# A change to a kernel

A Trainium2 kernel in raw Bass. Each change is traced through the code before it is run; then its result is given, and at the end why.

## The inputs

From the reference program:

~~~python
kernel_name = 'mk_flamingo_gated_d1_seqx_r4_68bb3c'
~~~

The reference program's inputs, by name, type and shape:

~~~text
x: float32 [16, 112, 512]
ctx_512: float32 [16, 375, 128]
g_xattn: float32 [1]
g_ffn: float32 [1]
L0_xattn_Wq: float32 [2048, 512]
L0_xattn_w_kc_q: float32 [16, 128, 384]
L0_xattn_w_kc_kv: float32 [16, 128, 128]
L0_xattn_W_qr: float32 [16, 384, 64]
L0_xattn_W_kr: float32 [16, 128, 64]
L0_xattn_Wo: float32 [512, 2048]
L0_ffn_gate_w: float32 [64, 512]
L0_ffn_gu_w: float32 [64, 256, 512]
L0_ffn_dp_w: float32 [64, 512, 128]
L0_ffn_sh_gate_w: float32 [128, 512]
L0_ffn_sh_up_w: float32 [128, 512]
L0_ffn_sh_down_w: float32 [512, 128]
L0_ffn_sh_gate1_w: float32 [1, 512]
~~~

## The kernel

This version passes the check below. Parts that the changes do not touch are left out, as marked.

~~~python
from contextlib import ExitStack
import numpy as np
import concourse.bass as bass
from concourse import mybir
F32 = mybir.dt.float32
F32R = mybir.dt.float32r
I32 = mybir.dt.int32
U32 = mybir.dt.uint32
ALU = mybir.AluOpType
ACT = mybir.ActivationFunctionType
AX_X = mybir.AxisListType.X
B, S, C = 16, 112, 512
L, D = 375, 128
H, K, Q, R = 16, 128, 384, 64
E, I, TOP = 64, 128, 8
EPS = 1e-5
P = 128
CJ = C // P
QC = 3
QW = Q // QC
QH = Q // 2
PERM = np.concatenate([np.arange(QW), QH + np.arange(QW), np.arange(QW, QH), QH + np.arange(QW, QH)])
LJ, LP = 3, L // 3
GB = 4
NG = B // GB
GT = GB * S
ROWS = H * S
RT = ROWS // P
TR = 96
MT = 3
CAP = TR * MT
ROUNDS = -(-(B * S - CAP) // TR)
STATIC = E * CAP
ENTRIES = STATIC + E * ROUNDS * TR
RING = 4
ROUND = 1.5 * 2 ** 23
def rope_tables(length, dim):
    inv = (1.0 / np.float32(10000.0) ** (np.arange(0, dim, 2, dtype=np.float32) / np.float32(dim))).astype(np.float32)
    f = (np.arange(length, dtype=np.float32)[:, None] * inv[None, :]).astype(np.float32)
    sin = np.repeat(np.sin(f), 2, axis=-1).astype(np.float32)
    cos = np.repeat(np.cos(f), 2, axis=-1).astype(np.float32)
    return sin, cos
def shape_constants():
    sq, cq = rope_tables(S, Q)
    sk, ck = rope_tables(L, D)
    sr = np.concatenate([-sq[:, :QH], sq[:, QH:]], axis=1)
    skn = np.concatenate([-sk[:, :D // 2], sk[:, D // 2:]], axis=1)
    cq, sr = cq[:, PERM], sr[:, PERM]
    sr[:, 2 * QW:] = np.concatenate([sr[:, -QW // 2:], sr[:, 2 * QW:-QW // 2]], axis=1)
    qt = lambda a: np.ascontiguousarray(a.T.reshape(QC, QW, S).transpose(1, 0, 2))
    lt = lambda a: np.ascontiguousarray(a.reshape(LJ, LP, D).transpose(1, 0, 2))
    tri = np.triu(np.ones((S, S), np.float32), 1)
    return {
        "c_cos_q": qt(cq), "c_sin_q": qt(sr), "c_cos_k": lt(ck), "c_sin_k": lt(skn),
        "c_ident": np.eye(P, dtype=np.float32),
        "c_before": tri,
        "c_ones": np.ones((S, P), np.float32),
        "c_expert": np.tile(np.arange(E, dtype=np.float32), (S, 1)),
        "c_token": np.ascontiguousarray(np.arange(B * S, dtype=np.float32).reshape(B, S).T),
        "c_minus_half": np.full((P, 1), -0.5, np.float32),
        "c_table": np.stack([B * S + np.arange(ENTRIES, dtype=np.float32) % CAP,
                             np.zeros(ENTRIES, np.float32)], axis=1),
        "c_expert_entries": np.tile(np.arange(E, dtype=np.float32) * CAP, (S, 1)),
        "c_expert_behind": np.tile(STATIC - CAP + np.arange(E, dtype=np.float32) * (ROUNDS * TR - CAP), (S, 1)),
        "c_pad_rows": np.zeros((CAP, C), np.float32),
    }
NQ = NG * H
NBK = -(-RT // 4)
TB = 4
TURN_LAG, ATTEND_LAG = 4, 2
ALL_LAGS = TURN_LAG + ATTEND_LAG + 1
HALF = GB // 2 * RT + ALL_LAGS
PASSES = [tuple(range(g * GB, (g + 1) * GB)) for g in range(NG - 1)] + [(B - 4, B - 3), (B - 2, B - 1)]
STEPS = ("norm", "turn", "router", "choose", "rank", "place", "shared", "scatter low", "scatter high")
SLOTS = (0, 1, 3, 4, 6, 7, 8, 9, 11)
NR = 24
R_LOGIT, R_VALUE, R_SHARED, R_MASK, R_SHIFT, R_RANKED, R_POS = 1, 2, 3, 7, 9, 15, 21
NF, NO, NX, NW, NV, NP = 6, 4, 8, 2, 4, 4
NE = 3
NXG = RING * CAP // P
NY = 2 * MT
GT_P, GT_R = STATIC // P, STATIC // TR
def between(g, slot):
    if g == 0:
        return []
    return [(step, (g - 1) * GB + i) for i in range(GB) for at, step in zip(SLOTS, STEPS) if 8 * i + at == slot]
LATE = {HALF + 2 + n * 3 // 2: (STEPS[n % len(STEPS)], B - GB + n // len(STEPS)) for n in range(2 * len(STEPS))}
B1, B2 = B - 2, B - 1
END = ([(s, B1, 6) for s in STEPS[:3]] + [(s, B2, 5) for s in STEPS[:2]] + [(s, B1, 6) for s in STEPS[3:7]]
       + [("router in", B2, 5)] + [(s, B1, 6) for s in STEPS[7:]] + [("router out", B2, 5)]
       + [(s, B2, 5) for s in STEPS[3:]])
ROPES = 7
def rope_done(m):
    return ROPES * (m // QC) + (2, 4, 7)[m % QC]
def scaled_by(n):
    if n % 2 == 0:
        return "act"
    g, t = n // (GB * RT), n % (GB * RT) + 2
    return "dve" if g == NG - 1 and HALF <= t else "pool"
SCALED = {}
for _n in range(B * RT):
    SCALED[_n] = scaled_by(_n), sum(scaled_by(m) == scaled_by(_n) for m in range(_n + 1))
def block_end(blk):
    return min(TB * blk + TB - 1, RT - 1)
def attend_at(t):
    i = t - TURN_LAG - ATTEND_LAG
    if not 0 <= i < GB * RT:
        return None
    b, tile = divmod(i, RT)
    return (b, tile // TB) if tile % TB == TB - 1 or tile == RT - 1 else None
def first_tile(x):
    return -(-x * CAP // P)
def tiles_for(x):
    return range(first_tile(x), first_tile(x + 1))
def build(nc, a, out):
    with ExitStack() as ctx:
        def kept(name, shape, dt=F32):
            return ctx.enter_context(nc.sbuf_tensor(name, shape, dt))
        def sem(name):
            return ctx.enter_context(nc.semaphore(name))
        bank = [ctx.enter_context(nc.psum_tensor(f"bank{i}", [P, 512], F32)) for i in range(8)]
        m_dram = nc.dram_tensor("m_dram", [H, QW, QC * D], F32).ap()
        wq_dram = nc.dram_tensor("wq_dram", [H, 2, P, CJ, K], F32).ap()
        wcq_dram = nc.dram_tensor("wcq_dram", [H, 2, K, Q], F32).ap()
        v_dram = nc.dram_tensor("v_dram", [H, D, C], F32).ap()
        xn2_dram = nc.dram_tensor("xn2_dram", [B * S + CAP, C], F32).ap()
        table = nc.dram_tensor("table", [ENTRIES, 2], F32).ap()
        cos_q = kept("cos_q", [QW, QC, S])
        sin_q = kept("sin_q", [QW, QC, S])
        cos_k = kept("cos_k", [LP, LJ, D])
        sin_k = kept("sin_k", [LP, LJ, D])
        ident = kept("ident", [P, P])
        before = kept("before", [S, S])
        ones = kept("ones", [S, P])
        expert = kept("expert", [S, E])
        token = kept("token", [S, B])
# ... lines 137 to 142 left out
        shared_out = kept("shared_out", [I, C])
        count = kept("count", [S, E])
        rounds = kept("rounds", [1, 1], I32)
        att_ctx = ExitStack()
        def sb(name, shape, dt=F32):
            return att_ctx.enter_context(nc.sbuf_tensor(name, shape, dt))
# ... lines 149 to 170 left out
        left = sb("left", [S, E])
        mask = sb("mask", [S, E])
        rank_sb = sb("rank_sb", [S, E])
        behind = sb("behind", [S, E])
# ... lines 175 to 185 left out
        with ExitStack() as turn_ctx:
            def turn_sb(name, shape, dt=F32):
                return turn_ctx.enter_context(nc.sbuf_tensor(name, shape, dt))
# ... lines 189 to 193 left out
        with ExitStack() as fold:
            def fsb(name, shape, dt=F32):
                return fold.enter_context(nc.sbuf_tensor(name, shape, dt))
# ... lines 197 to 201 left out
        q_t = [sb(f"q_t{p}", [D, GB, H, S], F32R) for p in "hl"]
        def q_rows(part, b, at, width):
            return q_t[part][:, b % GB, :, :].rearrange("d h s -> d (h s)")[:, at:at + width]
        att_ctx.close()
        w_gu = [kept(f"w_gu{i}", [P, CJ, 2 * I]) for i in range(NE)]
# ... lines 207 to 251 left out
        s_v_hi, s_v_lo, s_o, s_x2 = sem("s_v_hi"), sem("s_v_lo"), sem("s_o"), sem("s_x2_made")
        s_x2tr, s_x2t, s_sh, s_sh_a, s_route = sem("s_x2tr"), sem("s_x2t"), sem("s_sh"), sem("s_sh_a"), sem("s_route")
        s_xn2_st = sem("s_xn2_st")
        s_base_st = [sem(f"s_base_st{i}") for i in range(NX)]
# ... lines 256 to 269 left out
        def wait_attention_over(eng):
            eng.wait_ge(s_route, NR * B)
            eng.wait_ge(s_tab[0], 16 * TOP * (B // 2))
            eng.wait_ge(s_tab[1], 16 * TOP * (B // 2))
            eng.wait_ge(s_xn2_st, 16 * B)
            for i in range(NX):
                eng.wait_ge(s_base_st[i], 16 * (B // NX))
        def wait_adds_over(eng):
            eng.wait_ge(s_rounds, 5)
            for i in range(NY):
                eng.wait_ge(s_add[i], 16 * (E * MT // NY))
        def take(eng, name, value=1):
            eng.wait_ge(lp[name], value)
            eng.sem_clear(lp[name])
        def behind_loop(eng, body):
            n = eng.value_load(rounds[0:1, 0:1], min_val=0, max_val=ROUNDS)
            with eng.If(n > 0):
                with eng.Fori(0, n) as r:
                    with eng.Fori(0, E) as x:
                        body(eng, r, x)
        def sync(sp):
            sp.dma_start(ident[:], a["c_ident"]).then_inc(s_first, 16)
            sp.dma_start(minus_half[:], a["c_minus_half"]).then_inc(s_first, 16)
            def load_x(b):
                if b >= NX:
                    sp.wait_ge(s_base_st[b % NX], 16 * (b // NX))
                sp.dma_start(x_sb[b % NX][:], a["x"][b * S:(b + 1) * S, :]).then_inc(s_x[b % NX], 16)
            def load_wq(n):
                if n < H:
                    if n >= NW:
                        sp.wait_ge(s_wq_lo, n - NW + 1)
                    sp.dma_start(wq[n % NW][:], a["w_q"][n]).then_inc(s_wq_ld[n % NW], 16)
            def load_wcq(n):
                if n < H:
                    if n >= NW:
                        sp.wait_ge(s_wcq_lo, n - NW + 1)
                    sp.dma_start(wcq[n % NW][:], a["w_cq"][n]).then_inc(s_wcq_ld[n % NW], 16)
            def store_wq(n):
                if n < H:
                    sp.wait_ge(s_wq_hi, n + 1)
                    sp.wait_ge(s_wq_lo, n + 1)
                    for p in range(2):
                        sp.dma_start(wq_dram[n, p], wq_s[n % 2][p][:].bitcast(F32)).then_inc(s_wq_st[n % 2], 16)
            def store_wcq(n):
                if n < H:
                    sp.wait_ge(s_wcq_hi, n + 1)
                    sp.wait_ge(s_wcq_lo, n + 1)
                    for p in range(2):
                        sp.dma_start(wcq_dram[n, p], wcq_s[n % 2][p][:].bitcast(F32)).then_inc(s_wcq_st[n % 2], 16)
            def reload_wq(n):
                if H <= n < NQ:
                    sp.wait_ge(s_qp, n - 1)
                    if n == H:
                        for i in range(2):
                            sp.wait_ge(s_wq_st[i], 32 * H // 2)
                    for p in range(2):
                        sp.dma_start(wq_s[n % 2][p][:].bitcast(F32), wq_dram[n % H, p]).then_inc(s_wq_in[n % 2], 16)
            def reload_wcq(n):
                if H <= n < NQ:
                    sp.wait_ge(s_ql, QC * (n - 1))
                    if n == H:
                        for i in range(2):
                            sp.wait_ge(s_wcq_st[i], 32 * H // 2)
                    for p in range(2):
                        sp.dma_start(wcq_s[n % 2][p][:].bitcast(F32), wcq_dram[n % H, p]).then_inc(s_wcq_in[n % 2], 16)
            def load_mw(n):
                if n < NQ:
                    h = n % H
                    if n >= NW:
                        sp.wait_ge(s_qd, n - NW + 1)
                    sp.wait_ge(s_st[h % NF], 16 * (h // NF + 1))
                    sp.dma_start(m_w[n % NW][:], m_dram[h].rearrange("p (c d) -> p c d", d=D)).then_inc(s_mw_ld[n % NW], 16)
            def load_v(n):
                if n < len(PASSES) * H:
                    slot = H + n % H
                    if n >= NV:
                        sp.wait_ge(s_v_lo, n - NV + 1)
                    sp.wait_ge(s_st[slot % NF], 16 * (slot // NF + 1))
                    sp.dma_start(v_raw[n % NV][:], v_dram[n % H]).then_inc(s_vl[n % NV], 16)
            def load_wo(h):
                if h >= NO:
                    sp.wait_ge(s_fold, H + h - NO + 1)
                sp.dma_start(wo[:, h % NO, :], a["w_o"][h]).then_inc(s_wo[h % NO], 16)
            def load_context(b):
                if b:
                    sp.wait_ge(s_krope, 6 * (b - 1) + 3)
                sp.dma_start(kv_raw[:], a["ctx"][b].rearrange("(j p) d -> p j d", p=LP)).then_inc(s_kv, 16)
            def finish(step, b):
                if step == "norm":
                    sp.wait_ge(s_nm2, b + 1)
                    sp.dma_start(xn2_dram[b * S:(b + 1) * S, :], xn2[:]).then_inc(s_xn2_st, 16)
                if step == "shared":
                    sp.wait_ge(s_route, NR * (b + 1))
                    sp.dma_start(out[b * S:(b + 1) * S, :], x_sb[b % NX][:]).then_inc(s_base_st[b % NX], 16)
            for b in range(GB):
# ... lines 365 to 388 left out
            sp.dma_start(gates[:, 1:2], a["g_ffn"].partition_broadcast(P)).then_inc(s_late, 16)
            for dst, src in ((before, "c_before"), (ones, "c_ones"), (expert, "c_expert"), (token, "c_token"),
                             (expert_entries, "c_expert_entries"), (expert_behind, "c_expert_behind"),
                             (token_w, "token_w"), (shared_out, "shared_out")):
# ... lines 393 to 396 left out
            def passes(p):
                for h in range(H):
                    load_v(p * H + h + NV)
# ... lines 400 to 429 left out
            def load_expert(x):
                if x >= NE:
                    sp.wait_ge(s_ws_v, 2 * (x - NE + 1))
                sp.dma_start(w_gu[x % NE][:], a["w_gu"][x]).then_inc(s_ew[x % NE], 16)
                sp.dma_start(w_dp[x % NE][:], a["w_dp"][x]).then_inc(s_ew[x % NE], 16)
# ... lines 435 to 451 left out
            def body(eng, r, x):
                tile = STATIC // TR + x * ROUNDS + r
                eng.dma_start(w_gu[0][:], a["w_gu"][bass.ds(x, 1)].rearrange("one p j i -> p (one j) i"))\
                   .then_inc(lp["load"], 16)
                eng.dma_start(w_dp[0][:], a["w_dp"][bass.ds(x, 1)].rearrange("one i c -> i (one c)"))\
                   .then_inc(lp["load"], 16)
                eng.dma_start(l_entry[:], table.rearrange("(n m) w -> m n w", m=TR)[:, bass.ds(tile, 1), :]
                              .rearrange("m one w -> m (one w)")).then_inc(lp["load"], 16)
                take(eng, "stored")
            behind_loop(sp, body)
        def tensor(pe):
            def products(out_ap, weights, moving, first, last):
                (wh, wl), (mh, ml) = weights, moving
                pe.matmul(out_ap, wh, mh, start=first, stop=False)
                pe.matmul(out_ap, wh, ml, start=False, stop=False)
                return pe.matmul(out_ap, wl, mh, start=False, stop=last)
            def turn_x(b):
                pe.wait_ge(s_nm1, b + 1)
                if 0 < b < GB:
                    pe.wait_ge(s_xlow, b)
                if b >= GB:
                    pe.wait_ge(s_kt_lo, b - GB + 1)
                    if b % GB == 0 and b > GB:
                        pe.wait_ge(s_route, NR * (b - GB))
                for j in range(CJ):
                    m = pe.transpose(bank[7][:, j * S:(j + 1) * S], xn1[b % 2][:, j * P:(j + 1) * P], ident[0:S, 0:S])
                m.then_inc(s_xt, 1)
            def turn_context(b):
                pe.wait_ge(s_krope, 6 * (b + 1))
                if b == 0:
                    pe.wait_ge(s_fold_v, H)
                elif b + GB - 1 < B:
                    pe.wait_ge(s_xlow, b + GB)
                elif b == B - GB + 1:
                    pe.wait_ge(s_route, NR * (B - GB))
                elif b == B - 1:
                    pe.wait_ge(s_x2t, B - GB + 1)
                else:
# ... lines 490 to 513 left out
            def latent(g, h):
# ... lines 515 to 524 left out
                for c in range(QC):
# ... lines 526 to 528 left out
                    products(bank[1 + m % 4][0:QW, 0:GT], [w[:, c * QW:(c + 1) * QW] for w in wcq_s[n % 2]],
                             [x[:] for x in q_hk[h % 2]], True, True).then_inc(s_ql, 1)
            def to_context(g, h):
                n = g * H + h
                pe.wait_ge(s_mw_ld[n % NW], 16 * (n // NW + 1))
                if h:
                    pe.wait_ge(s_qd_lo, n)
                for c in range(QC):
                    pe.wait_ge(s_radd, QC * n + c + 1)
                    m = pe.matmul(bank[5][:, 0:GT], m_w[n % NW][:, c, :], q_rope[h % 2][:, c, :],
                                  start=(c == 0), stop=(c == QC - 1))
                m.then_inc(s_qd, 1)
            def score_tile(g, b, t):
                n = b * RT + t
                if t == 0:
                    pe.wait_ge(s_kt_lo, b + 1)
                    if b % GB == 0:
                        pe.wait_ge(s_qd_lo, (g + 1) * H)
                if n >= 3:
                    pe.wait_ge(s_exp, n - 2)
                products(bank[n % 3][:, 0:L + 1], [q_rows(p, b, t * P, P) for p in range(2)],
                         [k[:] for k in kv_t[b % 2]], True, True).then_inc(s_score, 1)
            def turn_tile(b, t):
                n = b * RT + t
                bk = 3 + n % 2
                who, value = SCALED[n]
                pe.wait_ge(s_scaled[who], value)
                if n >= 2:
                    pe.wait_ge(s_pt_lo, n - 1)
                if n == (B - GB) * RT + HALF - TURN_LAG:
                    pe.wait_ge(s_x2, B - GB + 1)
                for j in range(LJ):
                    m = pe.transpose(bank[bk][0:LP, j * P:(j + 1) * P], prob[n % NP][:, j * LP:(j + 1) * LP], ident[:])
                m.then_inc(s_pt, 1)
            def attend(g, b, blk):
                n, width = b * NBK + blk, min(TB, RT - TB * blk) * P
                bk = 5 + n % 2
                pe.wait_ge(s_pt_lo, b * RT + block_end(blk) + 1)
                if n >= 2:
                    pe.wait_ge(s_ctx_lo, n - 1)
                if b % GB == 0 and blk == 0 and g:
                    pe.wait_ge(s_route, NR * g * GB)
                if n == (B - 2) * NBK:
                    pe.wait_ge(s_x2, B - 2)
                for j in range(LJ):
                    m = products(bank[bk][:, 0:width], [k[:, j, :] for k in kv_r[b % 2]],
                                 [p[:, j, 0:width] for p in prob_t[n % 2]], j == 0, j == LJ - 1)
                m.then_inc(s_ctx, 1)
            def project_out(p):
                batches = PASSES[p]
                pe.wait_ge(s_ctx_lo, NBK * (batches[-1] + 1))
                if p < NG - 1:
                    pe.wait_ge(s_pt_lo, RT * (batches[-1] + 1))
                    pe.wait_ge(s_kt_lo, batches[-1] + 2)
                    pe.wait_ge(s_xlow, batches[-1] + GB + 1)
                elif p == NG - 1:
                    pe.wait_ge(s_pt_lo, RT * batches[0] + HALF - TURN_LAG)
                else:
                    pe.wait_ge(s_route, NR * (B - 2))
                for h in range(H):
                    n = p * H + h
                    pe.wait_ge(s_v_lo, n + 1)
                    for b in batches:
                        m = products(bank[4 + b % GB][0:S, :], [q[:, b % GB, h, :] for q in q_t],
                                     [v[:] for v in v_w[n % 2]], h == 0, h == H - 1)
                    m.then_inc(s_o, 1)
            def router_in(b, bk):
                pe.wait_ge(s_x2t, b + 1)
                if b == B - GB:
                    pe.wait_ge(s_kt_lo, B)
                for j in range(CJ):
                    m = pe.matmul(bank[bk][0:S, 0:E + 1 + 2 * I], xn2_t[:, j, :], token_w[:, j, :],
                                  start=(j == 0), stop=(j == CJ - 1))
                m.then_inc(s_sh, 1)
            def finish(step, b, bk):
                if step == "turn":
                    pe.wait_ge(s_nm2, b + 1)
                    if b % GB == 0 and b < B - GB:
                        pe.wait_ge(s_x2, b + GB)
                    elif b == B - 2:
                        pe.wait_ge(s_x2, B)
                    elif b == B - GB:
                        pe.wait_ge(s_kt_lo, B - 1)
                    elif b < B - 1:
                        pe.wait_ge(s_route, NR * b)
                    else:
                        pe.wait_ge(s_x2t, b)
                    for j in range(CJ):
                        m = pe.transpose(bank[7][:, j * S:(j + 1) * S], xn2[:, j * P:(j + 1) * P], ident[0:S, 0:S])
                    m.then_inc(s_x2tr, 1)
                if step in ("router", "router in"):
                    router_in(b, bk)
                if step == "rank":
                    pe.wait_ge(s_route, NR * b + R_MASK)
                    if b == B - 2:
                        pe.wait_ge(s_x2t, B)
                    pe.matmul(bank[7][0:S, 0:E], before[:], mask[:], start=True, stop=False)
                    pe.matmul(bank[7][0:S, 0:E], ones[:, 0:S], count[:], start=False, stop=True).then_inc(s_sh, 1)
                if step == ("place" if bk == 7 else "rank"):
                    pe.wait_ge(s_route, NR * b + (R_RANKED if bk == 7 else R_SHARED))
                    pe.transpose(bank[bk][:, 0:S], sh_w[:], ident[0:S, 0:S]).then_inc(s_sh, 1)
                if step == "place":
                    pe.wait_ge(s_sh_a, 4 * (b + 1))
                    pe.matmul(bank[bk][0:S, :], sh_wt[:], shared_out[:], start=True, stop=True).then_inc(s_sh, 1)
            pe.wait_ge(s_first, 32)
            for b in range(GB):
                turn_x(b)
            pe.wait_ge(s_fold_qr, 32)
            for h in range(H):
                bk = h % 8
                if h >= 8:
                    if h % 2:
                        pe.wait_ge(s_fold_v, (h - 8) // 2 + 1)
                    else:
                        pe.wait_ge(s_fold_a, (h - 8) // 2 + 1)
                if h == 7:
                    pe.wait_ge(s_xlow, GB)
                for c in range(QC):
                    m = pe.matmul(bank[bk][0:QW, c * D:(c + 1) * D], wqr[:, h, c * QW:(c + 1) * QW], wkr[:, h, :],
                                  start=True, stop=True)
                m.then_inc(s_fold, 1)
            pe.wait_ge(s_fold_kv, 16)
            for h in range(H):
                bk = h % 8
                pe.wait_ge(s_wo[h % NO], 16 * (h // NO + 1))
                if h % 2:
                    pe.wait_ge(s_fold_v, (h + 8) // 2 + 1)
                else:
                    pe.wait_ge(s_fold_a, (h + 8) // 2 + 1)
                pe.matmul(bank[bk][:], wkv[:, h, :], wo[:, h % NO, :], start=True, stop=True).then_inc(s_fold, 1)
            turn_context(0)
            for g in range(NG):
                for h in range(H + 2):
                    if h < H:
                        project(g, h)
                    if 1 <= h <= H:
                        latent(g, h - 1)
                    for step, b in between(g, 2 * h):
                        finish(step, b, 6)
                    if h >= 2:
                        to_context(g, h - 2)
                    for step, b in between(g, 2 * h + 1):
                        finish(step, b, 6)
                if g == 0:
# ... lines 673 to 694 left out
            wait_attention_over(pe)
            pe.matmul(bank[7][0:S, 0:E], ones[:, 0:S], count[:], start=True, stop=True).then_inc(s_total, 1)
            pe.wait_ge(s_index, 32)
            n = GT_P // 2
# ... lines 699 to 707 left out
            def turn(x):
                for n in tiles_for(x):
                    bk = n % 3
                    pe.wait_ge(s_xg[n % NXG], 16 * (n // NXG + 1))
                    if n >= 3:
                        pe.wait_ge(s_et_v, n - 2)
                    for j in range(CJ):
                        m = pe.transpose(bank[bk][:, j * P:(j + 1) * P], x_g[n % NXG][:, j * P:(j + 1) * P], ident[:])
                    m.then_inc(s_et, 1)
            def inner(x):
                pe.wait_ge(s_ws_v, 2 * (x + 1))
                pe.wait_ge(s_et_v, first_tile(x + 1))
                if x:
                    pe.wait_ge(s_inner, 4 * (x - 1) + 2)
                for bk, at in ((3, 0), (4, I)):
                    for j in range(CJ):
                        m = products(bank[bk][:, 0:CAP], [w[:, j, at:at + I] for w in w_gu_s[x % 2]],
                                     [t[:, j, x % RING * CAP:(x % RING + 1) * CAP] for t in xg_t], j == 0, j == CJ - 1)
                m.then_inc(s_gu, 1)
            def down(x):
                pe.wait_ge(s_inner, 4 * (x + 1))
                if x == 0:
                    pe.wait_ge(s_index_v, 3)
                for i in range(MT):
                    n = x * MT + i
                    if x and i % 2:
                        pe.wait_ge(s_y_v, x)
                    elif x:
                        pe.wait_ge(s_y_a, 2 * (x - 1) + i // 2 + 1)
                    products(bank[5 + i][0:TR, :], [w[:, i * TR:(i + 1) * TR] for w in e_inner_s[x % 2]],
                             [w[:] for w in w_dp_s[x % 3]], True, True).then_inc(s_down, 1)
            turn(0)
            for x in range(E + 1):
# ... lines 741 to 747 left out
            def body(eng, r, x):
# ... lines 749 to 752 left out
                take(eng, "turned")
                for bk, at in ((2, 0), (3, I)):
                    for j in range(CJ):
                        m = eng.matmul(bank[bk][:, 0:TR], w_gu[0][:, j, at:at + I], l_xt[:, j, :],
                                       start=(j == 0), stop=(j == CJ - 1))
                m.then_inc(lp["gu"], 1)
                take(eng, "inner")
                eng.matmul(bank[6][0:TR, :], e_inner[0][:, 0:TR], w_dp[0][:], start=True, stop=True)\
                   .then_inc(lp["down"], 1)
            behind_loop(pe, body)
        def vector(dve):
            def stats_x(b):
                dve.wait_ge(s_x[b % NX], 16 * (b // NX + 1))
                if b > GB:
                    dve.wait_ge(s_nm1, b)
                st = ln_stats[min(b, GB)]
                dve.bn_stats(st[:, 0:6], x_sb[b % NX][:]).then_inc(s_bn1, 1)
                dve.wait_ge(s_bn1, 2 * b + 1)
                dve.bn_aggr(st[:, 6:8], st[:, 0:6]).then_inc(s_bn1, 1)
            def norm_x(b):
                st = ln_stats[min(b, GB)]
                if b >= 2:
                    dve.wait_ge(s_xt, b - 1)
                dve.wait_ge(s_rs1, 2 * (b + 1))
                dve.tensor_scalar(xn1[b % 2][:], x_sb[b % NX][:], st[:, 6:7], st[:, 0:1], ALU.subtract, ALU.mult)\
                   .then_inc(s_nm1, 1)
            def turn_x(b):
                dve.wait_ge(s_xhi, b + 1)
                dve.tensor_tensor(xn_t[1][:, :, b % GB, :], bank[7][:, 0:CJ * S].rearrange("p (j s) -> p j s", j=CJ),
                                  xn_t[0][:, :, b % GB, :], ALU.subtract).then_inc(s_xlow, 1)
# ... lines 783 to 801 left out
            def turn_context(b):
                high, low = kv_t[b % 2]
                dve.wait_ge(s_kt_hi, b + 1)
                dve.tensor_tensor(low[:, 0:L], bank[7][:, 0:L], high[:, 0:L], ALU.subtract).then_inc(s_kt_lo, 1)
            def project(n):
                high, low = q_hk[n % 2]
                dve.wait_ge(s_hk_hi, n + 1)
                dve.tensor_tensor(low[:], bank[0][:, 0:GT], high[:], ALU.subtract).then_inc(s_hk_lo, 1)
            def latent(n):
                rope, half = q_rope[n % 2], QW // 2
                for c in range(QC):
# ... lines 813 to 820 left out
                    dve.tensor_tensor(rope[:, c, :].rearrange("p (b s) -> p b s", b=GB), src,
                                      cos_q[:, c, :].unsqueeze(1).to_broadcast([QW, GB, S]), ALU.mult).then_inc(s_rope, 1)
                    for at, to, size in ((0, 0, QW),) if c < 2 else ((0, half, half), (half, 0, half)):
                        table = sin_q[at:at + size, other, :].unsqueeze(1).to_broadcast([size, GB, S])
                        dve.tensor_tensor(q_sin[to:to + size, other, :].rearrange("p (b s) -> p b s", b=GB),
                                          src[at:at + size], table, ALU.mult).then_inc(s_rope, 1)
            def to_context(n):
                h = n % H
                dve.wait_ge(s_qd_hi, n + 1)
                dve.tensor_tensor(q_t[1][:, :, h, :], bank[5][:, 0:GT].rearrange("p (b s) -> p b s", b=GB),
                                  q_t[0][:, :, h, :], ALU.subtract).then_inc(s_qd_lo, 1)
            def score_tile(n):
                i = n % NP
                dve.wait_ge(s_score, n + 1)
                if n >= NP:
                    dve.wait_ge(s_exp, n - NP + 1)
                dve.tensor_reduce(row_max[:, i:i + 1], bank[n % 3][:, 0:L], AX_X, ALU.max, negate=True).then_inc(s_max, 1)
            def reciprocals(n):
                i = n % NP
                dve.wait_ge(s_exp, n + 1)
                if n >= NP:
                    who, value = SCALED[n - NP]
                    dve.wait_ge(s_scaled[who], value)
                dve.reciprocal(row_inv[:, i:i + 1], row_sum[:, i:i + 1]).then_inc(s_inv, 1)
            def normalise(n):
                i = n % NP
                if SCALED[n][0] == "dve":
                    dve.wait_ge(s_inv, n + 1)
                    dve.tensor_scalar(prob[i][:], prob[i][:], row_inv[:, i:i + 1], None, ALU.mult)\
                       .then_inc(s_scaled["dve"], 1)
            def split_low(b, t):
                n = b * RT + t
                high, low = (p[:, :, (t % TB) * P:(t % TB + 1) * P] for p in prob_t[(b * NBK + t // TB) % 2])
                dve.wait_ge(s_pt_hi, n + 1)
                dve.tensor_tensor(low, bank[3 + n % 2][0:LP, 0:LJ * P].rearrange("p (j r) -> p j r", j=LJ), high,
                                  ALU.subtract).then_inc(s_pt_lo, 1)
            def keep_context(b, blk):
                n, width = b * NBK + blk, min(TB, RT - TB * blk) * P
                dve.wait_ge(s_ctx_hi, n + 1)
                dve.tensor_tensor(q_rows(1, b, blk * TB * P, width), bank[5 + n % 2][:, 0:width],
                                  q_rows(0, b, blk * TB * P, width), ALU.subtract).then_inc(s_ctx_lo, 1)
# ... lines 862 to 866 left out
                    dve.tensor_tensor(low[:], v_raw[n % NV][:], high[:], ALU.subtract).then_inc(s_v_lo, 1)
                for b in PASSES[p]:
                    x, st = x_sb[b % NX], ln_stats[b % GB]
                    dve.wait_ge(s_o, (p + 1) * H)
                    if b == 0:
                        dve.wait_ge(s_tanh, 1)
                    dve.scalar_tensor_tensor(x[:], bank[4 + b % GB][0:S, :], tanh_g[0:S, 0:1], x[:], ALU.mult, ALU.add)\
                       .then_inc(s_x2, 1)
                    dve.wait_ge(s_x2, b + 1)
                    if b >= GB:
                        dve.wait_ge(s_nm2, b - GB + 1)
                    dve.bn_stats(st[:, 0:6], x[:]).then_inc(s_bn2, 1)
                    dve.wait_ge(s_bn2, 2 * b + 1)
                    dve.bn_aggr(st[:, 6:8], st[:, 0:6]).then_inc(s_bn2, 1)
            def router_out(b, bk):
                at = NR * b
                gate, up = (bank[bk][0:S, E + 1 + i * I:E + 1 + (i + 1) * I] for i in range(2))
                dve.wait_ge(s_sh_a, 4 * b + 2)
                if b:
                    dve.wait_ge(s_route, at)
                dve.tensor_copy(logit[:], bank[bk][0:S, 0:E + 1]).then_inc(s_route, 1)
                dve.scalar_tensor_tensor(sh_v[:], sh_t[:], 1.0, gate, ALU.add, ALU.mult).then_inc(s_route, 1)
                dve.wait_ge(s_route, at + R_VALUE)
                dve.scalar_tensor_tensor(sh_w[:], sh_v[:], 0.5, up, ALU.mult, ALU.mult).then_inc(s_route, 1)
            def choose(b):
                at, lg = NR * b, logit[:, 0:E]
                dve.wait_ge(s_route, at + R_SHARED)
                dve.max(top[:], lg).then_inc(s_route, 1)
                dve.wait_ge(s_route, at + 4)
                dve.max_index(top_i[:], top[:], lg).then_inc(s_route, 1)
                dve.match_replace(out=left[:], in_to_replace=top[:], in_values=lg, imm_value=-3.4028235e38)\
                   .then_inc(s_route, 1)
                dve.wait_ge(s_route, at + 6)
                dve.tensor_tensor(mask[:], left[:], lg, ALU.not_equal).then_inc(s_route, 1)
                dve.tensor_copy(pair[:, 0, :], top_i[:]).then_inc(s_route, 1)
                dve.tensor_scalar(small[:, 3:4], top[:, 0:1], -1.0, None, ALU.mult).then_inc(s_route, 1)
                dve.wait_ge(s_sh_a, 4 * b + 3)
                dve.reciprocal(small[:, 5:6], small[:, 4:5]).then_inc(s_route, 1)
                dve.wait_ge(s_route, at + 10)
                dve.tensor_tensor(small[:, 6:7], small[:, 5:6], tanh_g[0:S, 1:2], ALU.mult).then_inc(s_route, 1)
                dve.wait_ge(s_route, at + 11)
                if b >= 2:
                    dve.wait_ge(s_tab[b % 2], 16 * TOP * (b // 2))
                dve.tensor_scalar(entry[b % 2][:, :, 1], pair[:, 1, :], small[:, 6:7], None, ALU.mult).then_inc(s_route, 1)
                dve.tensor_copy(entry[b % 2][:, :, 0], token[:, b:b + 1].to_broadcast([S, TOP])).then_inc(s_route, 1)
            def place(b):
                at, ranks = NR * b, bank[7][0:S, 0:E]
                dve.wait_ge(s_sh, 4 * b + 2)
                dve.tensor_tensor(rank_sb[:], ranks, expert_entries[:], ALU.add).then_inc(s_route, 1)
                dve.scalar_tensor_tensor(behind[:], ranks, float(CAP), expert_behind[:], ALU.is_ge, ALU.mult)\
                   .then_inc(s_route, 1)
                dve.wait_ge(s_route, at + R_RANKED)
                dve.tensor_tensor(rank_sb[:], rank_sb[:], behind[:], ALU.add).then_inc(s_route, 1)
                dve.wait_ge(s_route, at + 16)
                dve.tensor_tensor(count[:], count[:], mask[:], ALU.add).then_inc(s_route, 1)
                each = [S, TOP, E]
                dve.tensor_tensor(scratch_e[:], expert[:].unsqueeze(1).to_broadcast(each),
                                  pair[:, 0, :].unsqueeze(2).to_broadcast(each), ALU.is_equal).then_inc(s_route, 1)
                dve.wait_ge(s_route, at + 18)
                dve.tensor_tensor(scratch_e[:], scratch_e[:], rank_sb[:].unsqueeze(1).to_broadcast(each), ALU.mult)\
                   .then_inc(s_route, 1)
                dve.wait_ge(s_route, at + 19)
                dve.tensor_reduce(pair[:, 2, :], scratch_e[:], AX_X, ALU.add).then_inc(s_route, 1)
                dve.wait_ge(s_route, at + 20)
                dve.tensor_copy(pos_i[b % 2][:], pair[:, 2, :]).then_inc(s_route, 1)
            def finish(step, b, bk):
                at = NR * b
                if step == "norm":
                    st = ln_stats[b % GB]
                    if b:
                        dve.wait_ge(s_xn2_st, 16 * b)
                        dve.wait_ge(s_x2tr, b)
                    dve.wait_ge(s_rs2, 2 * (b + 1))
                    dve.tensor_scalar(xn2[:], x_sb[b % NX][:], st[:, 6:7], st[:, 0:1], ALU.subtract, ALU.mult)\
                       .then_inc(s_nm2, 1)
                if step in ("router", "router out"):
                    router_out(b, bk)
                if step == "choose":
                    choose(b)
                if step == "place":
                    place(b)
                if step == "shared":
                    dve.wait_ge(s_sh, 4 * (b + 1))
                    dve.tensor_scalar(small[:, 1:2], small[:, 0:1], 1.0, 0.5, ALU.add, ALU.mult).then_inc(s_route, 1)
                    dve.wait_ge(s_route, at + R_POS + 1)
                    dve.tensor_tensor(small[:, 2:3], small[:, 1:2], tanh_g[0:S, 1:2], ALU.mult).then_inc(s_route, 1)
                    dve.wait_ge(s_route, at + R_POS + 2)
                    dve.scalar_tensor_tensor(x_sb[b % NX][:], bank[bk][0:S, :], small[:, 2:3], x_sb[b % NX][:],
                                             ALU.mult, ALU.add).then_inc(s_route, 1)
            dve.wait_ge(s_first, 32)
            for part in (*kv_t[0], *kv_t[1]):
                dve.tensor_scalar(part[:, L:L + 1], ident[:, 0:1], 0.0, None, ALU.mult).then_inc(s_pad, 1)
            dve.memset(count[:], 0.0).then_inc(s_pad, 1)
            for b in range(GB):
                stats_x(b)
# ... lines 962 to 1043 left out
            def turn(x):
                for n in tiles_for(x):
                    high, low = (t[:, :, n % NXG * P:(n % NXG + 1) * P] for t in xg_t)
                    dve.wait_ge(s_et_a, n + 1)
                    dve.tensor_tensor(low, bank[n % 3][:].rearrange("p (j t) -> p j t", j=CJ), high, ALU.subtract)\
                       .then_inc(s_et_v, 1)
            def split_expert(x):
                high, low = w_gu_s[x % 2]
                dve.wait_ge(s_ws_a, 2 * x + 1)
                dve.tensor_tensor(low[:], w_gu[x % NE][:], high[:], ALU.subtract).then_inc(s_ws_v, 1)
                high, low = w_dp_s[x % 3]
                dve.wait_ge(s_ws_a, 2 * x + 2)
                dve.tensor_tensor(low[:], w_dp[x % NE][:], high[:], ALU.subtract).then_inc(s_ws_v, 1)
# ... lines 1057 to 1071 left out
            def down(x):
                n = x * MT + 1
                dve.wait_ge(s_down, n + 1)
                if n >= NY:
                    dve.wait_ge(s_add[n % NY], 16 * (n // NY))
                dve.tensor_scalar(y_sb[n % NY][:], bank[6][0:TR, :], add_w[:, n:n + 1], None, ALU.mult).then_inc(s_y_v, 1)
# ... lines 1078 to 1088 left out
            def body(eng, r, x):
                take(eng, "load", 48)
                eng.tensor_copy(l_token[:], l_entry[:, 0:1]).then_inc(lp["token"], 1)
                take(eng, "tanh")
                eng.scalar_tensor_tensor(e_half[0][:, 0:TR], e_tanh[0][:, 0:TR], 1.0, bank[2][:, 0:TR], ALU.add,
                                         ALU.mult).then_inc(lp["half"], 1)
                take(eng, "half")
                eng.scalar_tensor_tensor(e_inner[0][:, 0:TR], e_half[0][:, 0:TR], 0.5, bank[3][:, 0:TR], ALU.mult,
                                         ALU.mult).then_inc(lp["inner"], 1)
            behind_loop(dve, body)
        def scalar(act):
            def turn_x(b):
                act.wait_ge(s_xt, b + 1)
                if b >= GB:
                    act.wait_ge(s_qp, b // GB * H)
                act.activation(xn_t[0][:, :, b % GB, :], bank[7][:, 0:CJ * S].rearrange("p (j s) -> p j s", j=CJ),
                               ACT.Copy).then_inc(s_xhi, 1)
            def turn_context(b):
                act.wait_ge(s_kt, b + 1)
                if b >= 2:
                    act.wait_ge(s_score, RT * (b - 1))
                act.activation(kv_t[b % 2][0][:, 0:L], bank[7][:, 0:L], ACT.Copy).then_inc(s_kt_hi, 1)
            def split_wq(n):
                if n < H:
                    act.wait_ge(s_wq_ld[n % NW], 16 * (n // NW + 1))
                    if n >= 2:
                        act.wait_ge(s_qp, n - 1)
                        act.wait_ge(s_wq_st[n % 2], 32 * (n // 2))
                    act.activation(wq_s[n % 2][0][:], wq[n % NW][:], ACT.Copy).then_inc(s_wq_hi, 1)
            def split_wcq(n):
                if n < H:
                    act.wait_ge(s_wcq_ld[n % NW], 16 * (n // NW + 1))
                    if n >= 2:
                        act.wait_ge(s_ql, QC * (n - 1))
                        act.wait_ge(s_wcq_st[n % 2], 32 * (n // 2))
                    act.activation(wcq_s[n % 2][0][:], wcq[n % NW][:], ACT.Copy).then_inc(s_wcq_hi, 1)
            def project(n):
                act.wait_ge(s_qp, n + 1)
                if n >= 2:
                    act.wait_ge(s_ql, QC * (n - 1))
                act.activation(q_hk[n % 2][0][:], bank[0][:, 0:GT], ACT.Copy).then_inc(s_hk_hi, 1)
            def to_context(n):
                g, h = divmod(n, H)
                act.wait_ge(s_qd, n + 1)
                if h == 0 and g:
                    act.wait_ge(s_o, g * H)
                if n == 0:
                    for i in range(NF):
                        act.wait_ge(s_st[i], 16 * len(range(i, 2 * H, NF)))
                act.activation(q_t[0][:, :, h, :], bank[5][:, 0:GT].rearrange("p (b s) -> p b s", b=GB), ACT.Copy)\
                   .then_inc(s_qd_hi, 1)
            def exponentials(n):
                i = n % NP
                act.wait_ge(s_max, n + 1)
                if n >= NP:
                    act.wait_ge(s_pt, n - NP + 1)
                    act.wait_ge(s_inv, n - NP + 1)
                act.activation(prob[i][:], bank[n % 3][:, 0:L], ACT.Exp, bias=row_max[:, i:i + 1],
                               accum_out=row_sum[:, i:i + 1]).then_inc(s_exp, 1)
            def normalise(n):
                i = n % NP
                if SCALED[n][0] == "act":
                    act.wait_ge(s_inv, n + 1)
                    act.activation(prob[i][:], prob[i][:], ACT.Copy, scale=row_inv[:, i:i + 1])\
                       .then_inc(s_scaled["act"], 1)
            def split_high(b, t):
                n, blk = b * RT + t, b * NBK + t // TB
                act.wait_ge(s_pt, n + 1)
                if blk >= 2:
                    act.wait_ge(s_ctx, blk - 1)
                act.activation(prob_t[blk % 2][0][:, :, (t % TB) * P:(t % TB + 1) * P],
                               bank[3 + n % 2][0:LP, 0:LJ * P].rearrange("p (j r) -> p j r", j=LJ), ACT.Copy)\
                   .then_inc(s_pt_hi, 1)
            def keep_context(b, blk):
                n, width = b * NBK + blk, min(TB, RT - TB * blk) * P
                act.wait_ge(s_ctx, n + 1)
                act.activation(q_rows(0, b, blk * TB * P, width), bank[5 + n % 2][:, 0:width], ACT.Copy)\
                   .then_inc(s_ctx_hi, 1)
            def project_out(p):
                for h in range(H):
                    n = p * H + h
                    act.wait_ge(s_vl[n % NV], 16 * (n // NV + 1))
                    if n >= 2:
                        act.wait_ge(s_o, n - 1)
                    act.activation(v_w[n % 2][0][:], v_raw[n % NV][:], ACT.Copy).then_inc(s_v_hi, 1)
            def router_out(b, bk):
                act.wait_ge(s_sh, 4 * b + 1)
                if b:
                    act.wait_ge(s_route, NR * b)
                act.activation(sh_t[:], bank[bk][0:S, E + 1:E + 1 + I], ACT.Tanh, scale=0.5).then_inc(s_sh_a, 1)
                act.activation(small[:, 0:1], bank[bk][0:S, E:E + 1], ACT.Tanh, scale=0.5).then_inc(s_sh_a, 1)
            def finish(step, b, bk):
                if step == "turn":
                    act.wait_ge(s_x2tr, b + 1)
                    if b:
                        act.wait_ge(s_sh, 4 * (b - 1) + 1)
                    act.activation(xn2_t[:], bank[7][:, 0:CJ * S].rearrange("p (j s) -> p j s", j=CJ), ACT.Copy)\
                       .then_inc(s_x2t, 1)
                if step in ("router", "router out"):
                    router_out(b, bk)
                if step == "choose":
                    act.wait_ge(s_route, NR * b + R_SHIFT)
                    act.activation(pair[:, 1, :], top[:], ACT.Exp, bias=small[:, 3:4], accum_out=small[:, 4:5])\
                       .then_inc(s_sh_a, 1)
                if step == ("place" if bk == 7 else "rank"):
                    act.wait_ge(s_sh, 4 * b + 3)
                    act.activation(sh_wt[:], bank[bk][:, 0:S], ACT.Copy).then_inc(s_sh_a, 1)
            act.dma_start(wqr[:], a["w_qr"]).then_inc(s_fold_qr, 16)
# ... lines 1197 to 1257 left out
            def turn(x):
                for n in tiles_for(x):
                    act.wait_ge(s_et, n + 1)
                    if n >= NXG:
                        act.wait_ge(s_gu, ((n - NXG + 1) * P - 1) // CAP + 1)
                    act.activation(xg_t[0][:, :, n % NXG * P:(n % NXG + 1) * P],
                                   bank[n % 3][:].rearrange("p (j t) -> p j t", j=CJ), ACT.Copy).then_inc(s_et_a, 1)
            def split_expert(x):
                act.wait_ge(s_ew[x % NE], 32 * (x // NE + 1))
                if x >= 2:
                    act.wait_ge(s_gu, x - 1)
                act.activation(w_gu_s[x % 2][0][:], w_gu[x % NE][:], ACT.Copy).then_inc(s_ws_a, 1)
                if x >= 3:
                    act.wait_ge(s_down, MT * (x - 2))
                act.activation(w_dp_s[x % 3][0][:], w_dp[x % NE][:], ACT.Copy).then_inc(s_ws_a, 1)
            def inner(x):
                act.wait_ge(s_gu, x + 1)
                if x >= 2:
                    act.wait_ge(s_inner, 4 * (x - 1))
                act.activation(e_tanh[x % 2][:], bank[3][:, 0:CAP], ACT.Tanh, scale=0.5).then_inc(s_tanh_e, 1)
            def down(x):
                for i in (0, 2):
                    n = x * MT + i
                    act.wait_ge(s_down, n + 1)
                    if n == 0:
                        act.wait_ge(s_index_v, 3)
                    if n >= NY:
                        act.wait_ge(s_add[n % NY], 16 * (n // NY))
                    act.activation(y_sb[n % NY][:], bank[5 + i][0:TR, :], ACT.Copy, scale=add_w[:, n:n + 1])\
                       .then_inc(s_y_a, 1)
# ... lines 1288 to 1298 left out
            def body(eng, r, x):
                take(eng, "turn")
                eng.activation(l_xt[:], bank[0][:, 0:CJ * TR].rearrange("p (j t) -> p j t", j=CJ), ACT.Copy)\
                   .then_inc(lp["turned"], 1)
                take(eng, "gu")
                eng.activation(e_tanh[0][:, 0:TR], bank[2][:, 0:TR], ACT.Tanh, scale=0.5).then_inc(lp["tanh"], 1)
                take(eng, "down")
                eng.activation(y_sb[0][:], bank[6][0:TR, :], ACT.Copy, scale=l_entry[:, 1:2]).then_inc(lp["y"], 1)
            behind_loop(act, body)
        def gpsimd(pool):
            def spread(st, s_bn, s_rs, b):
                pool.wait_ge(s_bn, 2 * (b + 1))
                pool.tensor_scalar(st[:, 0:1], st[:, 7:8], EPS, None, ALU.add).then_inc(s_rs, 1)
                pool.wait_ge(s_rs, 2 * b + 1)
                pool.tensor_tensor(st[:, 0:1], st[:, 0:1], minus_half[0:S, :], ALU.pow).then_inc(s_rs, 1)
            def split_wq(n):
                if n < H:
                    high, low = wq_s[n % 2]
                    pool.wait_ge(s_wq_hi, n + 1)
                    pool.tensor_tensor(low[:], wq[n % NW][:], high[:], ALU.subtract).then_inc(s_wq_lo, 1)
            def split_wcq(n):
                if n < H:
                    high, low = wcq_s[n % 2]
                    pool.wait_ge(s_wcq_hi, n + 1)
                    pool.tensor_tensor(low[:], wcq[n % NW][:], high[:], ALU.subtract).then_inc(s_wcq_lo, 1)
            def latent(n):
                o = q_rope[n % 2]
                for c in range(QC):
                    pool.wait_ge(s_rope, ROPES * n + (4, 4, 7)[c])
                    pool.tensor_tensor(o[:, c, :], o[:, c, :], q_sin[:, c, :], ALU.add).then_inc(s_radd, 1)
            def normalise(n):
                i = n % NP
                if SCALED[n][0] == "pool":
                    pool.wait_ge(s_inv, n + 1)
                    pool.tensor_scalar(prob[i][:], prob[i][:], row_inv[:, i:i + 1], None, ALU.mult)\
                        .then_inc(s_scaled["pool"], 1)
            def project_out(p):
                for b in PASSES[p]:
                    spread(ln_stats[b % GB], s_bn2, s_rs2, b)
            def finish(step, b):
                half = {"scatter low": range(TOP // 2), "scatter high": range(TOP // 2, TOP)}.get(step, ())
                for k in half:
                    if k % (TOP // 2) == 0:
                        pool.wait_ge(s_route, NR * b + R_POS)
                        pool.wait_ge(s_zero, 48)
                    pool.indirect_dma_start(table, bass.IndirectOffsetOnAxis(ap=pos_i[b % 2][:, k:k + 1], axis=0),
                                            entry[b % 2][:, k, :], None).then_inc(s_tab[b % 2], 16)
# ... lines 1346 to 1376 left out
            def gather(x):
                for n in tiles_for(x):
                    if n >= NXG:
                        pool.wait_ge(s_et, n - NXG + 1)
                    pool.indirect_dma_start(x_g[n % NXG][:], None, xn2_dram,
                                            bass.IndirectOffsetOnAxis(ap=gather_t[:, n:n + 1], axis=0))\
                        .then_inc(s_xg[n % NXG], 16)
# ... lines 1384 to 1405 left out
            def body(eng, r, x):
                take(eng, "token")
                eng.indirect_dma_start(x_g[0][0:TR, :], None, xn2_dram, bass.IndirectOffsetOnAxis(ap=l_token[:], axis=0))\
                   .then_inc(s_loop_gather, 16)
                eng.wait_ge(s_loop_gather, (r * E + x + 1) * 16)
                eng.nop().then_inc(lp["gather"], 1)
                take(eng, "y")
                eng.indirect_dma_start(out, bass.IndirectOffsetOnAxis(ap=l_token[:], axis=0), y_sb[0][:], None,
                                       compute_op=ALU.add).then_inc(s_loop_add, 16)
                eng.wait_ge(s_loop_add, (r * E + x + 1) * 16)
                eng.nop().then_inc(lp["stored"], 1)
# ... lines 1417 to 1423 left out
def lay_out(x, ctx_512, g_xattn, g_ffn, L0_xattn_Wq, L0_xattn_w_kc_q, L0_xattn_w_kc_kv, L0_xattn_W_qr, L0_xattn_W_kr,
# ... lines 1425 to 1443 left out
    arrays.update(shape_constants())
    return {k: np.ascontiguousarray(v) for k, v in arrays.items()}
def kernel(**inputs):
    import concourse.bacc as _bacc
    from concourse.bass_utils import run_bass_kernel_spmd as _run
    nc = _bacc.Bacc("TRN2", target_bir_lowering=False, num_devices=1)
    arrays = lay_out(**inputs)
    aps = {n: nc.dram_tensor(f"in_{n}", v.shape, mybir.dt.from_np(v.dtype), kind="ExternalInput").ap()
           for n, v in arrays.items()}
    out = nc.dram_tensor("out", [B * S + CAP, C], F32, kind="ExternalOutput").ap()
    build(nc, aps, out)
    r = _run(nc, [{f"in_{n}": v for n, v in arrays.items()}], core_ids=[0])
    return np.asarray(r.results[0]["out"])[:B * S].reshape(B, S, C)
~~~

## The check

Each version is built for the chip and then run in the instruction-level simulator with its race detector on. The run must end, and the outputs must be finite and agree with the reference within bounds. A version can fail by a data race, a semaphore race, a deadlock, NaN or inf, wrong values, a read of memory that it has not written, or a refusal by the build. The simulator fills memory that was never written with NaN and refuses most reads of bytes that still belong to an earlier tile. The race detector takes semaphore waits and drains, with what follows from them, as order. Queue order serves between TensorE's matmuls and transposes, except in the row-tile case below; on another engine it does not order a compute instruction's write after an earlier compute instruction's read, whatever the distance. It also counts as data races, when nothing orders them, two engines on one PSUM bank and 32-partition quadrant, reads included; two matmuls from different row tiles of one tiling mode into one bank and quadrant; and two Pool instructions in which different Q7 cores both read or both write the same 16 partitions, the cores being counted from each operand's start partition. A wait on an engine's compute instruction covers its earlier compute instructions. Most reads of SBUF or PSUM bytes last written under another tensor's name are refused, padding included.

## Change 1, to the kernel above

~~~diff
--- before.py
+++ after.py
@@ -72,7 +72,8 @@
 HALF = GB // 2 * RT + ALL_LAGS
 PASSES = [tuple(range(g * GB, (g + 1) * GB)) for g in range(NG - 1)] + [(B - 4, B - 3), (B - 2, B - 1)]
 STEPS = ("norm", "turn", "router", "choose", "rank", "place", "shared", "scatter low", "scatter high")
-SLOTS = (0, 1, 3, 4, 6, 7, 8, 9, 11)
+SLOTS, BATCH_SLOTS = (0, 4, 6, 7, 10, 11, 12, 12, 13), 7
+RANKS = CJ * S
 NR = 24
 R_LOGIT, R_VALUE, R_SHARED, R_MASK, R_SHIFT, R_RANKED, R_POS = 1, 2, 3, 7, 9, 15, 21
 NF, NO, NX, NW, NV, NP = 6, 4, 8, 2, 4, 4
@@ -83,7 +84,7 @@
 def between(g, slot):
     if g == 0:
         return []
-    return [(step, (g - 1) * GB + i) for i in range(GB) for at, step in zip(SLOTS, STEPS) if 8 * i + at == slot]
+    return [(step, (g - 1) * GB + i) for i in range(GB) for at, step in zip(SLOTS, STEPS) if BATCH_SLOTS * i + at == slot]
 LATE = {HALF + 2 + n * 3 // 2: (STEPS[n % len(STEPS)], B - GB + n // len(STEPS)) for n in range(2 * len(STEPS))}
 B1, B2 = B - 2, B - 1
 END = ([(s, B1, 6) for s in STEPS[:3]] + [(s, B2, 5) for s in STEPS[:2]] + [(s, B1, 6) for s in STEPS[3:7]]
@@ -609,7 +610,7 @@
                         pe.wait_ge(s_x2, B)
                     elif b == B - GB:
                         pe.wait_ge(s_kt_lo, B - 1)
-                    elif b < B - 1:
+                    elif B - GB < b < B - 1:
                         pe.wait_ge(s_route, NR * b)
                     else:
                         pe.wait_ge(s_x2t, b)
@@ -622,8 +623,9 @@
                     pe.wait_ge(s_route, NR * b + R_MASK)
                     if b == B - 2:
                         pe.wait_ge(s_x2t, B)
-                    pe.matmul(bank[7][0:S, 0:E], before[:], mask[:], start=True, stop=False)
-                    pe.matmul(bank[7][0:S, 0:E], ones[:, 0:S], count[:], start=False, stop=True).then_inc(s_sh, 1)
+                    pe.matmul(bank[7][0:S, RANKS:RANKS + E], before[:], mask[:], start=True, stop=False)
+                    pe.matmul(bank[7][0:S, RANKS:RANKS + E], ones[:, 0:S], count[:], start=False, stop=True)\
+                      .then_inc(s_sh, 1)
                 if step == ("place" if bk == 7 else "rank"):
                     pe.wait_ge(s_route, NR * b + (R_RANKED if bk == 7 else R_SHARED))
                     pe.transpose(bank[bk][:, 0:S], sh_w[:], ident[0:S, 0:S]).then_inc(s_sh, 1)
@@ -910,7 +912,7 @@
                 dve.tensor_scalar(entry[b % 2][:, :, 1], pair[:, 1, :], small[:, 6:7], None, ALU.mult).then_inc(s_route, 1)
                 dve.tensor_copy(entry[b % 2][:, :, 0], token[:, b:b + 1].to_broadcast([S, TOP])).then_inc(s_route, 1)
             def place(b):
-                at, ranks = NR * b, bank[7][0:S, 0:E]
+                at, ranks = NR * b, bank[7][0:S, RANKS:RANKS + E]
                 dve.wait_ge(s_sh, 4 * b + 2)
                 dve.tensor_tensor(rank_sb[:], ranks, expert_entries[:], ALU.add).then_inc(s_route, 1)
                 dve.scalar_tensor_tensor(behind[:], ranks, float(CAP), expert_behind[:], ALU.is_ge, ALU.mult)\
~~~

### Trace

1. The diff, in order.
- `SLOTS` becomes (0, 4, 6, 7, 10, 11, 12, 12, 13), and `BATCH_SLOTS` = 7 and `RANKS` = CJ·S = 448 are new.
- `between` spaces batches by 7 slots, not 8. This moves steps on every engine.
- PE `finish("turn")`: the wait `s_route >= NR * b` now serves only 12 < b < 15. Other batches that reach it fall to `pe.wait_ge(s_x2t, b)`.
- PE "rank": both matmuls move to bank 7, columns 448:512.
- DVE `place`: `ranks` reads bank 7, columns 448:512.

2. Shapes and range. 448 + 64 = 512 fp32, which is exactly one 2 KiB bank, so the operand fits. Both matmuls and both DVE reads use the same columns. The largest slot is 7·3 + 13 = 34, and the PE loop `for h in range(H + 2)` visits slots 0 to 35, so no step is dropped.

3. Schedule for g = 1.
- b = 0: norm 0, turn 4, router 6, choose 7, rank 10, place 11, shared 12, scatters 12 and 13.
- b = 1: norm 7, turn 11, router 13, choose 14, rank 17, place 18, shared 19.
- b = 3: turn 25, router 27, place 32, shared 33, last scatter 34.

In slot 11 the list comprehension runs over i first, so PE does place(0) and then turn(1). Under the old table turn(1) sat at slot 9 and carried a wait for `s_route` 24.

4. Semaphore counts. `s_sh` gets router 1, rank 2, transpose 3 and place 4 for each batch. Router(1) at slot 13 follows place(0) at 11, so the values 4b+1 to 4b+4 keep their meaning. `s_sh_a` gets two from router, one from choose and one from rank, and router(1) follows rank(0). `s_route` for batch 0 reaches 24 in shared at slot 12, before router(1) at 13. The counts hold.

5. Does the overlap make a cycle? DVE norm(1) at slot 7 waits for `s_xn2_st` 16 and `s_x2tr` 1. Both come from norm(0) and turn(0), which are earlier. PE rank(0) waits for R_MASK from choose(0) at slot 7. PE place(0) waits for `s_sh_a` 4, from ACT's copy in rank(0). Nothing printed waits on a later step. Some DVE, ACT, Pool and SP loops are left out, so their exact call sites are not visible.

6. Does rank(0) collide with ACT's read of turn(0) in bank 7? Rank waits for R_MASK, which follows `router_out`. That waits for `s_sh_a` 2, hence `s_sh` 1, hence PE's `s_x2t` wait after ACT's copy. The chain closes this pair.

7. Does turn(1) collide with DVE's read of the ranks in bank 7? PE writes `bank[7][:, j * S:(j + 1) * S]`, columns 0:448 on all 128 partitions. DVE place(0) reads `bank[7][0:S, RANKS:RANKS + E]` twice, for `rank_sb` and `behind`. The columns are disjoint, but the bank and quadrants are the same. The Trainium skill's PSUM page says that TensorE writing and VectorE reading one bank and quadrant at once is a collision, even at disjoint columns.

8. What orders that pair? Turn(1) on PE has these waits:
- `s_nm2 >= 2`, from DVE norm(1) at slot 7, four slots before place(0) at 11.
- `s_x2t >= 1`, from ACT's copy of turn(0).
- The PE instruction just before it, place(0), waited for `s_sh_a` 4. That comes from ACT's `sh_wt` copy after `s_sh` 3, and so from PE's transpose gated by R_SHARED = 3.

DVE's two reads start after `s_sh` 2 and raise `s_route` to 14 and 15. The highest `s_route` value PE has waited for is R_MASK = 7. To_context(g, 3), between rank(0) and place(0) on PE, waits for `s_radd` and `s_qd_lo`, which belong to rope and the query split; under the slot table these are not after DVE's place(0). The removed wait for `s_route` 24 was the one that covered the reads. The pair is unordered.

9. Later trips. For b = 2 and 3, turn(b) shares its slot with place(b−1) in the same way: slots 18 and 25. The same holds for b = 5 to 7 and 9 to 11. At b = 4 and 8 the branch `s_x2 >= b + GB` applies, at the start of a pass, so these batches do not take the changed wait.

10. Bank 6, the other thing behind the removed wait. PE place(0) writes the shared result into `bank[6][0:S, :]`, and DVE shared(0) reads it in the last `scalar_tensor_tensor`, with `s_route` going to 24. Router(1) on PE at slot 13 overwrites bank 6, columns 0:321, after only `s_x2t >= 2`. That increment follows turn(1) and ACT's `s_sh >= 1`, and neither depends on DVE shared(0). This is a second unordered pair, here over the same bytes; if router(1) lands first, the shared output takes wrong data.

11. `xn2_t`: ACT turn(1) rewrites it after `s_sh >= 1`, the end of router(0)'s matmuls. That closes. `small` and `sh_t`: ACT `router_out(1)` waits for `s_route` 24, which closes too.

12. The tail. For b = 13 and 14 the old waits remain (`s_route` and `s_x2`), and b = 15 keeps `s_x2t`. In END, rank(B−2) waits for `s_x2t` 16, so the last turn's copy is over before the ranks are written. Where `bk == 7`, the transpose waits for R_RANKED = 15, after both rank reads. These close.

13. Weighing. Bank 7 in slot 11 is met first, at b = 1 in pass g = 1: a PE write against DVE reads with no wait between them. Bank 6 at slot 13 comes next. Wrong values could only follow from the same missing order, and no deadlock shows. The only reservation is an ordering wait in unseen call sites, which the slot table makes unlikely. The forecast is a data race, a PSUM bank conflict.

Verdict before the run: it fails with a data race (chance of passing: 5 in 100).

### Result

The version failed with a data race.

~~~text
PsumBankConflict: PSUM bank conflict (core 0): DVE READ(bank7) and the earlier PE WRITE(bank7) both use PSUM bank 7, partitions 0-31, and nothing orders them: the earlier instruction is PE instruction #1312 and engine DVE is only synchronized with PE instructions through #1307.
Prior Instruction I-3309 :  PE Matmult out=[dt.float32@bank7_set+336:[[512, 128], [1, 112]]] in=[dt.float32@ident_set:[[128, 112], [1, 112]], dt.float32@xn2_set+384:[[512, 112], [1, 128]]] start_tensor_calc=True stop_tensor_calc=True is_transpose=True tile_size=(128, 128) tile_position=(0, 0)  update:S[s_x2tr]++1
Current Instruction I-12592 : DVE TensorTensor wait:S[s_sh]>=2 out=[dt.float32@rank_sb_set:[[64, 112], [1, 64]]] in=[dt.float32@bank7_set+448:[[512, 112], [1, 64]], dt.float32@expert_entries_set:[[64, 112], [1, 64]]] op=AluOpType.add  update:S[s_route]++1
~~~

## Trying a fix

Step 8 found this: PE #1312, `bank7_set+336`, is the turn's transpose j = 3; DVE's `rank_sb` read at +448 knows PE only through #1307. Turn needs the previous batch's R_RANKED, sparing the overlap. Step 10's bank 6 slip needs NR * b before the router.

~~~diff
--- before.py
+++ after.py
@@ -598,4 +598,6 @@
                 if b == B - GB:
                     pe.wait_ge(s_kt_lo, B)
+                if b % GB and b < B - GB:
+                    pe.wait_ge(s_route, NR * b)
                 for j in range(CJ):
                     m = pe.matmul(bank[bk][0:S, 0:E + 1 + 2 * I], xn2_t[:, j, :], token_w[:, j, :],
@@ -611,6 +613,6 @@
                     elif b == B - GB:
                         pe.wait_ge(s_kt_lo, B - 1)
-                    elif B - GB < b < B - 1:
-                        pe.wait_ge(s_route, NR * b)
+                    elif b < B - 1:
+                        pe.wait_ge(s_route, NR * b if b > B - GB else NR * (b - 1) + R_RANKED)
                     else:
                         pe.wait_ge(s_x2t, b)
~~~

Count 15 of the previous batch follows both rank reads, and count 24 follows the shared read of bank 6 at slot 12, before the router at 13. The new risk is a cycle: place and the next turn share a slot. DVE's place needs only the earlier rank matmuls, and #1307 precedes the transposes, so none is expected. Moved steps at left-out call sites, especially around pass ends, could still hide another fault. Chance of passing: 82 in 100.

The patched version passed the check.

The pass shows that with the two waits the run met no conflict on either bank, and that the place and turn sharing a slot make no cycle; the patched version was not run on a chip. It cures the fault and keeps the spacing of 7. It gives up the overlap of turn's writes with place's rank reads, and it also holds the router of the batches it names until the previous batch's shared step is done. The turn wait was not run without the router wait, so the need for the router wait is unproven. That no cycle was expected leaned on left-out DVE call sites.

## Why change 1 failed

The deciding rule, in the check and in the Trainium skill's PSUM page, is that two engines may not use one bank and quadrant together, even at disjoint columns. Before the change `s_route >= NR * b` protected these lines, with shared(0) at slot 8 and turn(1) at slot 9. By that page a chip that overlaps them raises `PSUM_COLLISION` and can return wrong ranks.

The trace in hindsight. The forecast before the first run was right. Step 8 decided it, by listing turn(1)'s waits and finding none after DVE's two rank reads; steps 3 and 7 supplied the shared slot 11 and the shared bank, and these steps hold. The message settles the bank 7 pair. Step 10's bank 6 pair was never reported by a run, and part of its case rests on left-out waits in `project` and `latent`; the patched version guards it with `pe.wait_ge(s_route, NR * b)` in `router_in`. Step 5's freedom from a cycle leaned on unprinted call sites; the patched version, with the same slots, one wait replaced in turn and one added in the router, ran to its end.

To carry over. When a schedule table is compressed and a wait narrowed, recompute the order of the steps on each engine, and for each PSUM bank and quadrant that two engines use find the wait, or chain of waits, that orders one engine's access after the other's. Disjoint columns of one bank and quadrant give no protection.
